# A change to a kernel

A Trainium2 kernel in raw Bass. Each change is traced through the code before it is run; then its result is given, and at the end why.

## The inputs

From the reference program:

~~~python
kernel_name = 'mk_macaron_d1_jaxref_r8_69a2a2'
_drawn_inputs = setup_inputs
def setup_inputs(seed: int=0):
    np.random.seed(seed)
    _w = jnp.asarray
    def _L0_attn_setup():
        import jax, jax.numpy as jnp
        import numpy as np
        COSINE_SIM_SCALE = 8.0
        LN_EPS = 1e-05
        HEADS = 8
        def _l2norm(t, eps=1e-12):
            return t * jax.lax.rsqrt(jnp.sum(t * t, axis=-1, keepdims=True) + eps)
        key = jax.random.key(seed)
        k1, k2, k3 = jax.random.split(key, 3)
        b, n, dim = (2, 256, 128)
        inner = 64
        return {'x': jax.random.normal(k1, (b, n, dim), dtype=jnp.float32), 'ln_w': jnp.ones((dim,), dtype=jnp.float32), 'ln_b': jnp.zeros((dim,), dtype=jnp.float32), 'w_qkv': jax.random.normal(k2, (dim, 3 * inner), dtype=jnp.float32) * 0.02, 'w_out': jax.random.normal(k3, (inner, dim), dtype=jnp.float32) * 0.02}
    _L0_attn_in = _L0_attn_setup()
    def _L0_ffn_setup():
        import jax, jax.numpy as jnp
        import numpy as np
        TEMPERATURE = 0.5
        CAPACITY_FACTOR = 1.25
        TOP_K = 1
        key = jax.random.key(seed)
        ks = jax.random.split(key, 5)
        B, S, D, H, E = (4, 256, 128, 256, 8)
        s = 0.02
        return {'x': jax.random.normal(ks[0], (B, S, D), jnp.float32), 'gate_w': jax.random.normal(ks[1], (E, D), jnp.float32) * s, 'gate_b': jnp.zeros((E,), jnp.float32), 'rms_w': jnp.ones((E,), jnp.float32), 'w1': jax.random.normal(ks[2], (E, D, H), jnp.float32) * s, 'b1': jnp.zeros((E, H), jnp.float32), 'w2': jax.random.normal(ks[3], (E, H, D), jnp.float32) * s, 'b2': jnp.zeros((E, D), jnp.float32)}
    _L0_ffn_in = _L0_ffn_setup()
    _d = {'L0_attn_x': _L0_attn_in['x'], 'L0_attn_ln_w': _L0_attn_in['ln_w'], 'L0_attn_ln_b': _L0_attn_in['ln_b'], 'L0_attn_w_qkv': _L0_attn_in['w_qkv'], 'L0_attn_w_out': _L0_attn_in['w_out'], 'L0_ffn_gate_w': _L0_ffn_in['gate_w'], 'L0_ffn_gate_b': _L0_ffn_in['gate_b'], 'L0_ffn_rms_w': _L0_ffn_in['rms_w'], 'L0_ffn_w1': _L0_ffn_in['w1'], 'L0_ffn_b1': _L0_ffn_in['b1'], 'L0_ffn_w2': _L0_ffn_in['w2'], 'L0_ffn_b2': _L0_ffn_in['b2']}
    _x0 = _d['L0_attn_x']
    _d['L0_attn_x'] = jax.random.normal(jax.random.fold_in(jax.random.key(seed), 1), (2, 1024, 128), dtype=_x0.dtype)
    del _x0
    return _d
def setup_inputs(seed=0):
    import zlib
    import numpy as np
    out = dict(_drawn_inputs(seed))
    spreads = {'L0_attn_ln_w': (1.0, 0.6),
     'L0_attn_ln_b': (0.0, 0.8),
     'L0_ffn_gate_b': (0.0, 0.8),
     'L0_ffn_rms_w': (1.0, 0.6),
     'L0_ffn_b1': (0.0, 0.1),
     'L0_ffn_b2': (0.0, 0.1)}
    factors = {'L0_attn_w_qkv': 4.813, 'L0_attn_w_out': 4.617, 'L0_ffn_gate_w': 8.0}
    for name, (base, spread) in spreads.items():
        noise = np.random.default_rng([zlib.crc32(name.encode()), seed]).standard_normal(out[name].shape)
        drawn = base * np.exp(spread * noise) if base else spread * noise
        out[name] = jnp.asarray(drawn.astype(out[name].dtype))
    for name, factor in factors.items():
        out[name] = (out[name] * factor).astype(out[name].dtype)
    return out
~~~

## The kernel

This version passes the check below. Parts that the changes do not touch are left out, as marked.

~~~python
from contextlib import ExitStack
import concourse.bass as bass
import numpy as np
from concourse import mybir
from concourse.alu_op_type import AluOpType as ALU
P = 128
BATCH, SEQ, DIM = 2, 1024, 128
TOKENS = BATCH * SEQ
TILES = TOKENS // P
GROUP_TILES = 4
GROUP = GROUP_TILES * P
GROUPS = TOKENS // GROUP
# ... lines 13 to 15 left out
PART = CHUNKS * P // WEIGHT_PARTS
WARM_UP = 12
LAG = 3
RING = 4
VECTOR_ROUNDS = ((1, 2, 5, 7, 11, 13, 15), (1, 3, 6, 7, 12, 13, 15))
HEADS, HEAD_DIM = 8, 8
INNER = HEADS * HEAD_DIM
QUADS = 2
ROW = 32
SPREAD = ROW // QUADS
BLOCKS = GROUP // ROW
SCALE = 8.0
# ... lines 28 to 36 stand in the diff
AT = dict(ln_stats=(0, 1), ln_aggregate=3, ln_normalise=(5, 7), ln_transpose=9, ln_copy=9, residual=(0, 1),
          gate_product=3, gate_logits=4, gate_shift=9, gate_tanh=11, gate_weight=12, att_stats=(3, 4),
          att_aggregate=6, att_normalise=(9, 11), att_transpose=14, att_copy=13, att_qkv=15, qk_squares=0,
          qk_copy=1, qk_sums=0, qk_guesses=1, qk_high=10, qk_transpose=12, q_copy=12, k_copy=12)
AT_ZERO = dict(AT, ln_stats=(2, 3), ln_aggregate=4, gate_logits=5)
AT_THIRD = dict(AT, ln_normalise=(6, 7), att_normalise=(10, 11), gate_shift=11, gate_tanh=12, gate_weight=13)
AT_LAST = dict(AT, ln_aggregate=5, ln_copy=7, residual=(0, 0), gate_product=5, gate_shift=11, gate_tanh=12,
               gate_weight=13, att_stats=(3, 4), att_normalise=(8, 9), att_transpose=12, att_copy=12, att_qkv=13,
               qk_copy=1, qk_guesses=1, qk_high=8, qk_transpose=11, q_copy=11, first_scores=12)
AT_FIRST = dict(AT, gate_product=8, gate_logits=8, gate_shift=12, gate_tanh=13, gate_weight=14)
BANK_H, BANK_Y, BANK_LN, BANK_YT, BANK_GATE = 0, 4, 5, 5, 7
BANK_YT_LAST = 6
BANK_QT, BANK_KT = 6, 7
FIRST_BANKS = BANK_LN, BANK_QT
# ... lines 51 to 53 left out
def score_items(q_group):
    full = [[(kt, 0, GROUP, 0)] for kt in range(GROUP_TILES * q_group)]
    d = GROUP_TILES * q_group
    diagonal = [[(d, 0, 512, 0)], [(d + 1, 128, 384, 0), (d + 3, 384, 128, 384)], [(d + 2, 256, 256, 0)]]
    return full + diagonal
def build(nc, x, ln_w, ln_b, w_qkv, w_out, gate_w, gate_b, rms_w, w1, b1, w2, b2, out):
# ... lines 60 to 66 left out
    with ctx:
        def sb(name, shape, dt=f32):
            return ctx.enter_context(nc.sbuf_tensor(name, shape, dt))
        def sem(name):
            return ctx.enter_context(nc.semaphore(name))
# ... lines 72 to 115 left out
        newton = sb("newton", [P, GROUP_TILES, 2 * HEADS])
        qk_raw = sb("qk_raw", [P, GROUP_TILES, 2 * INNER])
        qkn = sb("qkn", [P, 2, GROUP_TILES * HEADS, HEAD_DIM])
        q_stack = sb("q_stack", [P, GROUP_TILES * HEADS, ROW], f16)
        k_stack = sb("k_stack", [P, GROUP_TILES * HEADS, ROW], f16)
# ... lines 121 to 127 stand in the diff
        o_feat = sb("o_feat", [P, GROUP])
        ps = ctx.enter_context(nc.psum_tensor("ps", [P, 8, GROUP], f32))
        x_in = [sem(f"x_in{g}") for g in range(GROUPS)]
        small_in, b2_in, rows_in, wqkv_in, wout_in = (sem(n) for n in ("small_in", "b2_in", "rows_in", "wqkv_in", "wout_in"))
        w1_in = [sem(f"w1_in{k}") for k in range(WEIGHT_PARTS)]
# ... lines 133 to 140 left out
        bn_done, mv_done, var_done, rstd_done, xn_done, ln_t, xf_done = (
            [sem(f"{n}_{kind}") for kind in ("ffn", "att")]
            for n in ("bn_done", "mv_done", "var_done", "rstd_done", "xn_done", "ln_t", "xf_done"))
# ... lines 144 to 149 left out
        y_evac, y_t, resid = sem("y_evac"), sem("y_t"), sem("resid")
        qkv_mm, qkv_copied, sq_done, seed_done, newton_done, qkn_done, hi16_done, stack_done, stack_t, qT_done, kT_done = (
            sem(n) for n in ("qkv_mm", "qkv_copied", "sq_done", "seed_done", "newton_done", "qkn_done", "hi16_done",
                             "stack_done", "stack_t", "qT_done", "kT_done"))
        scores_done, exp_done, mask_done, pv_done = (sem(n) for n in ("scores_done", "exp_done", "mask_done", "pv_done"))
        v_zero = sem("v_zero")
        o_copied, rden_done, o_scaled_done, o_ready = sem("o_copied"), sem("rden_done"), sem("o_scaled_done"), sem("o_ready")
# ... lines 157 to 201 stand in the diff
            return v_ones[:, tiles, 4 * quad:4 * quad + 4, v_part(quad)]
        def vector_rounds(layer, c):
            return c in VECTOR_ROUNDS[layer]
        def rounded_until(layer, F, c):
            first, second = (len(chunks) for chunks in VECTOR_ROUNDS)
            here = sum(i <= c for i in VECTOR_ROUNDS[layer])
            return first * F + here if layer == 0 else second * F + (first - second) * GROUPS + here
        def ffn_groups(eng, layer, group):
            group(0)
            if layer == 0:
                for g in range(1, GROUPS - 1):
                    group(g)
            else:
                with eng.Fori(1, GROUPS - 1) as g:
                    group(g)
            group(GROUPS - 1)
# ... lines 218 to 221 left out
        def v_columns(qkv, quad):
            at = 2 * INNER + INNER // QUADS * quad
            return qkv[:, :, at:at + INNER // QUADS].rearrange("p t (h d) -> p t h d", h=4)
        def zero_fill(eng, tiles, done):
            eng.memset(v_ones[:, tiles, 0:4, HEAD_DIM + 1:ROW], 0.0).then_inc(done, 1)
            eng.memset(v_ones[:, tiles, 4:8, 0:SPREAD], 0.0).then_inc(done, 1)
            eng.memset(v_ones[:, tiles, 4:8, SPREAD + HEAD_DIM + 1:ROW], 0.0).then_inc(done, 1)
# ... lines 229 to 253 left out
        def low_features(eng, g):
            part = ds(g * GROUP, GROUP)
            eng.tensor_tensor(xT_lo[:, part], xf[:, FFN, :], xT_hi[:, part].bitcast(f32), ALU.subtract).then_inc(xT_ready, 1)
        def unit_vectors(eng, p):
            if p < LAST:
                eng.wait_ge(qkv_copied, p + 1)
            else:
                eng.wait_ge(job_emptied, job_number["qkv", 1] + 1)
# ... lines 262 to 282 left out
        def _(sp):
# ... lines 284 to 315 left out
            for g in range(GROUPS):
                for tiles in (halves if g == LAST else (range(GROUP_TILES),)):
                    t0, t1 = 4 * g + tiles[0], 4 * g + tiles[-1] + 1
                    sp.wait_ge(resid, GROUP_TILES * GROUPS + t1)
                    sp.dma_start(out_d[:, t0:t1, :], x_sb[:, t0:t1, :]).then_inc(out_stored, 16)
            sp.wait_ge(out_stored, 16 * (GROUPS + 1))
        @block.tensor
        def _(pe):
            def ln_transpose(kind, n, others):
# ... lines 325 to 327 left out
                pe.wait_ge(xf_done[kind], n)
                pe.wait_ge(xf_done[1 - kind], others)
                for i in range(GROUP_TILES):
                    if at_start:
                        pe.wait_ge(xn_done[kind], i + 1)
                    bank = FIRST_BANKS[i // 2] if at_start else BANK_LN
# ... lines 334 to 337 left out
            def gate_product(F):
                pe.wait_ge(xf_done[FFN], F + 1)
# ... lines 340 to 344 left out
            def up(layer, F, c, g):
# ... lines 346 to 348 left out
                bank = ps[:, BANK_H + c % RING, :]
# ... lines 350 to 365 left out
                pe.matmul(bank, w1_hi[:, w], xT_lo[:, cols_g], start=False, stop=True).then_inc(up_done, 1)
# ... lines 367 to 382 left out
            def y_transposes(F, bank=BANK_YT, ln_groups=GROUPS, att_groups=LAST):
                pe.wait_ge(y_evac, F + 1)
                if bank == BANK_LN:
                    pe.wait_ge(xf_done[FFN], ln_groups)
                    if att_groups:
                        pe.wait_ge(xf_done[ATT], att_groups)
                else:
                    pe.wait_ge(qkv_copied, LAST)
                for i in range(GROUP_TILES):
                    m = pe.transpose(ps[:, bank, P * i:P * i + P], yT[:, P * i:P * i + P], ident[:, :])
                m.then_inc(y_t, 1)
            def ffn_group(layer, g):
                F = GROUPS * layer + g
                last = isinstance(g, int) and g == LAST
                first = isinstance(g, int) and g == 0
                operands = layer == 0
                at = schedule(layer, g)
                for c in range(CHUNKS):
# ... lines 401 to 406 left out
                    if c == 0:
                        if layer or not first:
                            pe.wait_ge(y_evac, F)
                        down(layer, F, 0)
                        if not first:
                            y_transposes(F - 1, ln_groups=F + 1, att_groups=g - 1 if operands else LAST)
                    if layer == 1 and first and c == 3:
                        fill(len(jobs) - 1)
                    if c == at["gate_product"]:
                        if operands and g >= 3:
                            pe.wait_ge(kT_done, g - 2)
                        if operands and g >= 2:
                            pe.wait_ge(qkv_copied, g - 1)
                        if layer == 1 and first:
                            pe.wait_ge(job_emptied, len(jobs))
                        gate_product(F)
                    if operands and last and c == at["first_scores"]:
                        pe.wait_ge(qT_done, 1)
                        pe.wait_ge(kT_done, 1)
                        pe.wait_ge(gelu_done, CHUNKS * GROUPS - 2)
                        scores(0)
                    if c == at["ln_transpose"] and not last:
                        if layer or not first:
                            pe.wait_ge(resid, GROUP_TILES * F)
                        ln_transpose(FFN, F + 1, max(g - 1, 0) if layer == 0 else LAST)
                    if operands and g >= 2 and c == at["qk_transpose"]:
                        stack_transposes(g - 2)
                    if operands and g >= 1 and c == at["att_transpose"]:
                        pe.wait_ge(resid, GROUP_TILES * F)
# ... lines 436 to 442 stand in the diff
            def qkv_products(p):
                if p == 0:
                    pe.wait_ge(wqkv_in, 16)
                pe.wait_ge(xf_done[ATT], p + 1)
                if p == LAST - 1:
                    pe.wait_ge(qT_done, p)
                else:
                    pe.wait_ge(gate_logits_done, p + 2)
                    pe.wait_ge(qT_done, p)
                    pe.wait_ge(kT_done, p)
                for i in range(GROUP_TILES):
                    m = pe.matmul(ps[:, qkv_banks(p)[i // 2], 192 * (i % 2):192 * (i % 2) + 192], xf[:, ATT, P * i:P * i + P],
                                  wqkv_sb[:, :], start=True, stop=True)
                m.then_inc(qkv_mm, 1)
            def transpose_stack(stack, bank):
                dst = ps[:, bank, :].bitcast(f16)
                for quad in range(QUADS):
                    for i in range(GROUP_TILES):
                        src = stack[:, HEADS * i + 4 * quad:HEADS * i + 4 * quad + 4, :].rearrange("p h r -> p (h r)")
                        m = pe.transpose(dst[:, GROUP * quad + P * i:GROUP * quad + P * i + P], src, ident16[:, :])
                return m
            def stack_transposes(p):
                pe.wait_ge(stack_done, 2 * p + 2)
                pe.wait_ge(qkv_copied, p + 1)
                pe.wait_ge(gate_logits_done, p + 3)
                pe.wait_ge(qT_done, p)
# ... lines 469 to 509 stand in the diff
                bank = ps[:, job_bank(n), :]
                if n:
                    pe.wait_ge(job_emptied, n)
                if n == 0 or pair_of_job(n) != pair_of_job(n - 1):
                    pe.wait_ge(o_copied, pair_of_job(n))
                tiles = [slice(P * i, P * i + P) for i in range(GROUP_TILES)]
                if kind in ("q_stack", "k_stack"):
                    pe.wait_ge(stack_done, 2 * arg + 2)
                    m = transpose_stack(q_stack if kind == "q_stack" else k_stack, job_bank(n))
                elif kind in ("ln", "ffn_ln"):
                    norm = ATT if kind == "ln" else FFN
                    pe.wait_ge(xn_done[norm], GROUP_TILES * (LAST + 1 if kind == "ln" else GROUPS + 1))
                    for i, tile in enumerate(tiles):
                        m = pe.transpose(bank[:, tile], xn[:, norm, i, :], ident[:, :])
                elif kind == "qkv":
                    for i in halves[arg]:
                        m = pe.matmul(bank[:, 192 * (i % 2):192 * (i % 2) + 192], xf[:, ATT, tiles[i]], wqkv_sb[:, :],
                                      start=True, stop=True)
                elif kind == "project":
                    pair, half = arg
                    pe.wait_ge(o_ready, pair + 1)
                    for tile in tiles if half is None else [tiles[i] for i in halves[half]]:
                        m = pe.matmul(bank[:, tile], o_feat[:, tile], wout_sb[:, :], start=True, stop=True)
                m.then_inc(job_filled, 1)
            def keep_busy(times):
                for _ in range(times):
                    pe.matmul(ps[:, BANK_H + RING - 1, 0:P], ones[:, :], ones[:, :], start=True, stop=True)
# ... lines 537 to 540 left out
            pe.transpose(ps[:, BANK_GATE, 0:SMALL], small[:, :], ident[0:SMALL, 0:SMALL])
            pe.wait_ge(b2_in, 16)
            pe.matmul(ps[:, BANK_GATE, COL_B2:COL_B2 + 1], b2_sb[:, :], ones[0:EXPERTS, 0:1],
                      start=True, stop=True).then_inc(small_t, 1)
            keep_busy(2)
            ln_transpose(FFN, 0, 0)
            keep_busy(2)
            for c in range(LAG):
                up(0, 0, c, 0)
# ... lines 550 to 584 stand in the diff
                if half == 0:
                    pe.wait_ge(xf_done[FFN], 2 * GROUPS)
                for i in halves[half]:
                    m = pe.transpose(ps[:, bank, P * i:P * i + P], yT[:, P * i:P * i + P], ident[:, :])
                m.then_inc(y_t, 1)
        @block.scalar
        def _(act):
            def ffn_features(layer, F, g):
                act.wait_ge(ln_t[FFN], F + 1 - layer)
                act.wait_ge(xT_ready, F)
                act.wait_ge(gate_mm, F)
                nc.scalar.activation(xf[:, FFN, :], ps[:, BANK_LN, :], ACT.Copy).then_inc(xf_done[FFN], 1)
                act.wait_ge(xf_done[FFN], F + 1)
                nc.scalar.activation(xT_hi[:, ds(g * GROUP, GROUP)], xf[:, FFN, :], ACT.Copy).then_inc(hi_done, 1)
            def affine_features(p):
                act.wait_ge(ln_t[ATT], p + 1)
                act.wait_ge(qkv_mm, p)
                nc.scalar.activation(xf[:, ATT, :], ps[:, BANK_LN, :], ACT.Identity, bias=cols[:, COL_LNB:COL_LNB + 1],
                                     scale=cols[:, COL_LNW:COL_LNW + 1]).then_inc(xf_done[ATT], 1)
            def qkv_halves(p):
                return [(half, ps[:, qkv_banks(p)[half], 0:384].rearrange("p (t c) -> p t c", t=2)) for half in range(2)]
# ... lines 606 to 610 left out
            def copy_qkv(p):
# ... lines 612 to 617 left out
                for half, qkv in qkv_halves(p):
                    for quad in range(QUADS):
                        last = nc.scalar.activation(v_of(slice(4 * p + 2 * half, 4 * p + 2 * half + 2), quad),
                                                    v_columns(qkv, quad), ACT.Copy)
                last.then_inc(qkv_copied, 1)
            def copy_k(p):
                act.wait_ge(stack_t, p + 1)
                nc.scalar.activation(kT[:, :, GROUP * p:GROUP * p + GROUP],
                                     ps[:, BANK_KT, :].bitcast(f16).rearrange("p (a q) -> p a q", a=QUADS),
                                     ACT.Copy).then_inc(kT_done, 1)
# ... lines 628 to 636 left out
            def gelu(layer, F, c):
                n = CHUNKS * F + c
                act.wait_ge(up_done, n + 1)
                slot = c % RING
                bias = cols[:, COL_B1 + c:COL_B1 + c + 1]
                if not (isinstance(n, int) and n < RING):
                    act.wait_ge(split_done, n - RING + 1)
                    act.wait_ge(down_done, n - RING + 1)
                first = nc.scalar.activation(h[:, slot, :], ps[:, BANK_H + slot, :], ACT.Gelu, bias=bias)
                if not vector_rounds(layer, c):
# ... lines 647 to 659 stand in the diff
                if not (isinstance(F, int) and F == 0):
                    act.wait_ge(y_t, F)
                at_end = isinstance(F, int) and F == 2 * GROUPS - 1
                width = GROUP // 2 if at_end else GROUP
                for q0 in range(0, GROUP, width):
                    nc.scalar.activation(yT[:, q0:q0 + width], ps[:, BANK_Y, q0:q0 + width], ACT.Identity,
                                         bias=cols[:, COL_B2:COL_B2 + 1]).then_inc(y_evac, 1)
            def ffn_group(layer, g):
                F = GROUPS * layer + g
                last = isinstance(g, int) and g == GROUPS - 1
                first = isinstance(g, int) and g == 0
                operands = layer == 0
                at = schedule(layer, g)
                for c in range(CHUNKS):
                    if layer == 0 and first and c in (2, 5):
                        weight_hi(2 + c // 5)
                    if operands and last and c == CHUNKS - LAG + 1:
                        nc.scalar.activation(table_use[:, 1:2], ones[:, 0:1], ACT.Exp)
                    if operands and c == CHUNKS - 1 and last:
                        exp_scores(0)
                        exp_scores(1)
# ... lines 681 to 697 left out
                    if c == at["ln_copy"] and not last:
# ... lines 699 to 701 left out
            def weight_hi(k):
                part = slice(PART * k, PART * k + PART)
                act.wait_ge(w2_in[k], 16)
                nc.scalar.activation(w2_hi[:, part], w2_raw[:, part], ACT.Copy).then_inc(w2_hi_ready, 1)
# ... lines 706 to 709 left out
            nc.scalar.activation(xT_hi[:, 0:GROUP // 2], ps[:, BANK_LN, 0:GROUP // 2], ACT.Copy).then_inc(first_half_hi, 1)
            act.wait_ge(ln_t[FFN], 1)
            nc.scalar.activation(xT_hi[:, GROUP // 2:GROUP], ps[:, FIRST_BANKS[1], GROUP // 2:GROUP], ACT.Copy).then_inc(hi_done, 1)
# ... lines 713 to 715 left out
            for half in range(2):
                part = slice(GROUP // 2 * half, GROUP // 2 * half + GROUP // 2)
                copied = nc.scalar.activation(xf[:, FFN, part], ps[:, FIRST_BANKS[half], part], ACT.Copy)
            copied.then_inc(xf_done[FFN], 1)
            gelu(0, 0, 1)
# ... lines 721 to 728 stand in the diff
        @block.vector
        def _(dve):
            def x_tile(g, i):
                return x_sb[:, ds(4 * g + i, 1), :].rearrange("p a d -> p (a d)")
            def stats(kind, g, tiles):
# ... lines 734 to 781 left out
            def split(layer, F, c):
                n = CHUNKS * F + c
                slot = c % RING
# ... lines 785 to 787 left out
                if vector_rounds(layer, c):
                    dve.tensor_copy(h_hi[:, slot, :], h[:, slot, :]).then_inc(h_hi_done, 1)
# ... lines 790 to 817 left out
            def copy_k(p):
                dve.wait_ge(stack_t, p + 1)
                dve.tensor_copy(kT[:, :, GROUP * p:GROUP * p + GROUP],
                                ps[:, BANK_KT, :].bitcast(f16).rearrange("p (a q) -> p a q", a=QUADS)).then_inc(kT_done, 1)
            def copy_qkv(p):
# ... lines 823 to 827 left out
                for half, qkv in enumerate(halves_qkv):
                    for quad in range(QUADS):
                        last = dve.tensor_copy(v_of(slice(4 * p + 2 * half, 4 * p + 2 * half + 2), quad), v_columns(qkv, quad))
                last.then_inc(qkv_copied, 1)
            def own_squares(p):
                if p == LAST:
                    dve.wait_ge(job_emptied, job_number["qkv", 1] + 1)
                else:
                    dve.wait_ge(qkv_copied, p + 1)
                dve.tensor_tensor(sq[:, :, :], qk_raw[:, :, :], qk_raw[:, :, :], ALU.mult).then_inc(sq_done, 2)
            def stacks(p):
                dve.wait_ge(qkn_done, 2 * p + 2)
                if p == LAST:
                    dve.wait_ge(job_filled, job_number["k_stack", p - 1] + 1)
# ... lines 842 to 846 left out
            def copy_q(p):
                dve.wait_ge(stack_t, p + 1)
                dve.tensor_copy(qT[:, :, GROUP * p:GROUP * p + GROUP],
                                ps[:, BANK_QT, :].bitcast(f16).rearrange("p (a q) -> p a q", a=QUADS)).then_inc(qT_done, 1)
            def ffn_group(layer, g):
                F = GROUPS * layer + g
                last = isinstance(g, int) and g == LAST
                first = isinstance(g, int) and g == 0
                operands = layer == 0
                at = schedule(layer, g)
                for c in range(CHUNKS):
                    if c == at["ln_aggregate"] and not last:
                        wait_stats(FFN, F + 1)
# ... lines 860 to 903 left out
                    if layer == 1 and first:
# ... lines 905 to 908 left out
                        if c == 4:
                            dve.wait_ge(job_emptied, len(jobs))
# ... lines 911 to 918 left out
            def first_stats(F):
                stats(FFN, 0, range(GROUP_TILES))
                wait_stats(FFN, F)
                aggregate(FFN)
            def first_halves():
                for half, landed in enumerate((x_in_first, x_in[0])):
                    dve.wait_ge(landed, 16)
                    stats(FFN, 0, halves[half])
                    dve.wait_ge(bn_done[FFN], 2 * half + 2)
                    aggregate(FFN, halves[half])
            def weight_parts(k):
                part = slice(PART * k, PART * k + PART)
                dve.wait_ge(w1_in[k], 16)
                dve.tensor_copy(w1_hi[:, part], w1_raw[:, part]).then_inc(w1_hi_ready, 1)
                dve.wait_ge(w1_hi_ready, k + 1)
# ... lines 934 to 940 stand in the diff
                dve.reciprocal(rden[:, :, :], split_rows[:, :, :, HEAD_DIM]).then_inc(rden_done, 1)
                dve.wait_ge(rden_done, pair + 1)
                if pair == 0:
                    dve.wait_ge(o_zero, 1)
                dve.tensor_tensor(o_scaled[:, :, :].rearrange("p b (q s) -> p b q s", q=QUADS)[:, :, :, 0:HEAD_DIM],
                                  split_rows[:, :, :, 0:HEAD_DIM],
                                  rden[:, :, :].unsqueeze(3).to_broadcast([P, BLOCKS, QUADS, HEAD_DIM]),
                                  ALU.mult).then_inc(o_scaled_done, 1)
                dve.wait_ge(o_scaled_done, pair + 1)
                if pair:
                    dve.wait_ge(job_filled, job_number["project", (pair - 1, 1)] + 1)
                dve.transpose(o_feat[:, :], o_scaled[:, :, :].rearrange("p b r -> p (b r)")).then_inc(o_ready, 1)
            def empty(n):
                _, kind, arg = jobs[n]
                bank = ps[:, job_bank(n), :]
                dve.wait_ge(job_filled, n + 1)
                if kind == "q_stack":
                    dve.tensor_copy(qT[:, :, GROUP * arg:GROUP * arg + GROUP],
                                    bank.bitcast(f16).rearrange("p (a q) -> p a q", a=QUADS)).then_inc(job_emptied, 1)
                elif kind == "k_stack":
                    dve.tensor_copy(kT[:, :, GROUP * arg:GROUP * arg + GROUP], bank.bitcast(f16).rearrange("p (a q) -> p a q", a=QUADS)).then_inc(job_emptied, 1)
                elif kind == "ln":
                    dve.wait_ge(qkv_mm, LAST)
                    dve.tensor_scalar(xf[:, ATT, :], bank, cols[:, COL_LNW:COL_LNW + 1], cols[:, COL_LNB:COL_LNB + 1],
                                      ALU.mult, ALU.add).then_inc(job_emptied, 1)
                elif kind == "qkv":
# ... lines 967 to 970 left out
                    for quad in range(QUADS):
                        last = dve.tensor_copy(v_of(slice(t0, t0 + 2), quad), v_columns(qkv, quad))
                    last.then_inc(job_emptied, 1)
                elif kind == "ffn_ln":
                    dve.wait_ge(gate_mm, GROUPS)
                    dve.tensor_copy(xf[:, FFN, :], bank).then_inc(xf_done[FFN], 1)
                    dve.wait_ge(xf_done[FFN], GROUPS + 1)
                    dve.tensor_copy(xT_hi[:, 0:GROUP], bank).then_inc(job_emptied, 1)
                elif kind == "project":
                    pair, half = arg
                    b, qg, _ = units[QUADS * pair]
                    t0 = SEQ // P * b + GROUP_TILES * qg
                    first, end = (0, GROUP_TILES) if half is None else (halves[half][0], halves[half][1] + 1)
                    xi = x_sb[:, t0 + first:t0 + end, :].rearrange("p t d -> p (t d)")
                    dve.tensor_tensor(xi, bank[:, P * first:P * end], xi, ALU.add).then_inc(job_emptied, 1)
# ... lines 986 to 991 left out
            dve.tensor_copy(cols[:, :], ps[:, BANK_GATE, 0:SMALL + 1]).then_inc(cols_ready, 1)
            for half, rounded in enumerate((first_half_hi, hi_done)):
                part = slice(GROUP // 2 * half, GROUP // 2 * half + GROUP // 2)
# ... lines 995 to 1002 left out
            dve.wait_ge(resid, GROUP_TILES * GROUPS)
# ... lines 1004 to 1008 left out
            for n, (at, kind, arg) in enumerate(jobs[:-1]):
# ... lines 1010 to 1016 left out
                if (kind, arg) == ("project", (0, 1)):
                    stacks(LAST - 1)
                    dve.wait_ge(job_emptied, n + 1)
# ... lines 1020 to 1029 left out
                if kind == "ffn_ln":
                    dve.wait_ge(job_emptied, n + 1)
                    low_features(dve, 0)
            dve.wait_ge(job_emptied, len(jobs) - 1)
# ... lines 1034 to 1039 left out
        def _(pool):
# ... lines 1041 to 1045 left out
            def ln_once(n):
                pool.wait_ge(mv_done[FFN], GROUP_TILES * n + GROUP_TILES)
                add_eps(FFN, mean_var[:, FFN, :, 1])
                pool.wait_ge(var_done[FFN], n + 1)
                pool.wait_ge(xn_done[FFN], GROUP_TILES * n)
                power(rstd[:, FFN, :], var_eps[:, FFN, :]).then_inc(rstd_done[FFN], 1)
# ... lines 1052 to 1061 left out
            def ffn_group(layer, g):
                F = GROUPS * layer + g
                last = isinstance(g, int) and g == LAST
# ... lines 1065 to 1084 left out
            pool.affine_select(ident[:, :], ones[:, :], [[1, P]], ALU.is_equal, 0.0, base=0,
                               channel_multiplier=-1).then_inc(const_ready, 1)
            pool.memset(stack_words(q_stack), 0.0).then_inc(const_self, 1)
            pool.memset(stack_words(k_stack), 0.0).then_inc(const_self, 1)
            pool.memset(wout_sb[:, :], 0.0).then_inc(const_self, 1)
            for quad in range(QUADS):
                one = SPREAD * quad + HEAD_DIM
                pool.memset(v_ones[:, :, 4 * quad:4 * quad + 4, one:one + 1], 1.0).then_inc(const_self, 1)
            zero_fill(pool, slice(TILES // 2, TILES), const_self)
            ln_once(0)
            for k in range(4):
                part = slice(PART * k, PART * k + PART)
                pool.wait_ge(w2_hi_ready, k + 1)
                if k == 0:
                    pool.wait_ge(xn_done[FFN], GROUP_TILES)
                pool.tensor_tensor(w2_lo[:, part], w2_raw[:, part], w2_hi[:, part].bitcast(f32),
                                   ALU.subtract).then_inc(w2_ready, 1)
            ffn_group(0, 0)
            pool.wait_ge(const_ready, 1)
# ... lines 1104 to 1120 stand in the diff
           "L0_ffn_rms_w", "L0_ffn_w1", "L0_ffn_b1", "L0_ffn_w2", "L0_ffn_b2"]
def kernel(**inputs):
    import concourse.bacc as bacc
    from concourse.bass_utils import run_bass_kernel_spmd
    nc = bacc.Bacc("TRN2", target_bir_lowering=False, num_devices=1)
    arrays, args = {}, []
    for name in _INPUTS:
        a = np.ascontiguousarray(inputs[name])
        arrays[f"in_{name}"] = a
        args.append(nc.dram_tensor(f"in_{name}", a.shape, mybir.dt.from_np(a.dtype), kind="ExternalInput").ap())
    out = nc.dram_tensor("out_x", (BATCH, SEQ, DIM), mybir.dt.float32, kind="ExternalOutput").ap()
    build(nc, *args, out)
    return run_bass_kernel_spmd(nc, [arrays], core_ids=[0]).results[0]["out_x"]
~~~

## The check

Each version is built for the chip and then run in the instruction-level simulator with its race detector on. The run must end, and the outputs must be finite and agree with the reference within bounds. A version can fail by a data race, a semaphore race, a deadlock, NaN or inf, wrong values, a read of memory that it has not written, or a refusal by the build. The simulator fills memory that was never written with NaN and refuses most reads of bytes that still belong to an earlier tile.

## Change 1, to the kernel above

~~~diff
--- before.py
+++ after.py
@@ -28,9 +28,10 @@
 LN_EPS = 1e-5
 L2_EPS = 1e-12
 RMS_EPS = float(np.finfo(np.float32).eps)
-S_SETS = 3
-P_SLOTS = 8
-PV_LAG = 3
+SET = 3
+P_SETS = 5
+EARLY_SETS = 3
+PV_LAG, PV_LAG_MASKED = 3, 4
 FFN, ATT = 0, 1
 Q_GROUPS = SEQ // GROUP
 LAST = GROUPS - 1
@@ -121,7 +122,7 @@
         qT = sb("qT", [P, QUADS, TOKENS], f16)
         kT = sb("kT", [P, QUADS, TOKENS], f16)
         v_ones = sb("v_ones", [P, TILES, HEADS, ROW])
-        probs = sb("probs", [P, P_SLOTS, 2, GROUP])
+        probs = sb("probs", [P, P_SETS, SET, GROUP])
         o_blocks = sb("o_blocks", [P, BLOCKS, ROW])
         o_scaled = sb("o_scaled", [P, BLOCKS, ROW])
         rden = sb("rden", [P, BLOCKS, QUADS])
@@ -157,45 +158,81 @@
         o_zero = sem("o_zero")
         job_filled, job_emptied = sem("job_filled"), sem("job_emptied")
         units = [(b, qg, quad) for b in range(BATCH) for qg in range(Q_GROUPS) for quad in range(QUADS)]
-        steps = []
-        for u, (b, qg, quad) in enumerate(units):
+        pairs = len(units) // QUADS
+        slots, steps = [], []
+        for pair in range(pairs):
+            b, qg, _ = units[QUADS * pair]
             items = score_items(qg)
             for k, item in enumerate(items):
-                for pair in range(2):
-                    steps.append(dict(unit=u, b=b, qg=qg, quad=quad, pair=pair, item=item, first=(k == 0),
-                                      last=(k == len(items) - 1), local=k,
-                                      diagonal=any(kt >= GROUP_TILES * qg for kt, *_ in item)))
+                width = sum(w for _, _, w, _ in item)
+                together = width < GROUP
+                diagonal = any(kt >= GROUP_TILES * qg for kt, *_ in item)
+                first_slot = len(slots)
+                for quads in ([range(QUADS)] if together else [[quad] for quad in range(QUADS)]):
+                    for j in range(4):
+                        slots.append(dict(pair=pair, b=b, qg=qg, item=item, diagonal=diagonal, j=j, opens=(k == 0),
+                                          heads=[(quad, width * n) for n, quad in enumerate(quads)]))
+                for quad in range(QUADS):
+                    steps.append(dict(pair=pair, b=b, quad=quad, item=item, diagonal=diagonal,
+                                      slot=first_slot if together else first_slot + 4 * quad,
+                                      base=width * quad if together else 0,
+                                      opens=(k == 0 and quad == 0),
+                                      closes=(k == len(items) - 1 and quad == QUADS - 1)))
+        quad_steps = len(steps)
+        sizes = [2] * EARLY_SETS
+        sizes += [SET] * ((len(slots) - sum(sizes)) // SET - 1) + [2, 1]
+        assert sum(sizes) == len(slots)
+        first_slot = [sum(sizes[:n]) for n in range(len(sizes))]
+        set_of_slot = [n for n, size in enumerate(sizes) for _ in range(size)]
+        slots_of = [range(first_slot[n], first_slot[n] + sizes[n]) for n in range(len(sizes))]
+        def set_bank(n):
+            return 2 * (n % 2) if n < EARLY_SETS else SET * (n % 2)
+        def banks_free_after(n):
+            mine = range(set_bank(n), set_bank(n) + sizes[n])
+            users = [m for m in range(n) if any(bank in mine for bank in range(set_bank(m), set_bank(m) + sizes[m]))]
+            return max(users) + 1 if users else 0
+        def steps_reading(n):
+            return [k for k, st in enumerate(steps) if any(set_of_slot[st["slot"] + j] == n for j in range(4))]
+        def mask_regions(n):
+            regions = []
+            for i, slot in enumerate(slots_of[n]):
+                if not slots[slot]["diagonal"]:
+                    continue
+                starts = sorted(at + base for _, base in slots[slot]["heads"] for *_, at in slots[slot]["item"])
+                if regions and regions[-1][2] == starts and regions[-1][1] == i:
+                    regions[-1][1] = i + 1
+                else:
+                    regions.append([i, i + 1, starts])
+            return regions
         masks_until, n_masks = [], 0
-        for st in steps:
-            n_masks += len(st["item"]) if st["diagonal"] else 0
+        for n in range(len(sizes)):
+            n_masks += sum(len(starts) for _, _, starts in mask_regions(n))
             masks_until.append(n_masks)
-        quad_steps = len(steps) // 2
-        quads_until_unit = [max(i for i, st in enumerate(steps) if st["unit"] == u) // 2 + 1 for u in range(len(units))]
-        last_quad = [n - 1 for n in quads_until_unit]
+        last_set = [set_of_slot[st["slot"] + 3] for st in steps]
+        turn_of_step = [last_set[k] + (PV_LAG_MASKED if st["diagonal"] else PV_LAG) for k, st in enumerate(steps)]
+        turn_of_step = [max(turn_of_step[:k + 1]) for k in range(quad_steps)]
+        steps_until_pair = [sum(st["pair"] <= pair for st in steps) for pair in range(pairs)]
+        last_mask_of_pair = [max(n for n in range(len(sizes)) if any(slots[i]["pair"] == pair and slots[i]["diagonal"] for i in slots_of[n]))
+                             for pair in range(pairs)]
         halves = ((0, 1), (2, 3))
         SEED_OPS = 4
-        pairs = len(units) // QUADS
-        first_of_pair = [0] + [quads_until_unit[QUADS * i - 1] for i in range(1, pairs)]
+        first_of_pair = [0] + steps_until_pair[:-1]
         q1, q2, q3 = first_of_pair[1:]
         jobs = [(q1, "ln", LAST), (q1 + 1, "project", (0, 0)), (q1 + 2, "project", (0, 1)),
                 (q1 + 5, "qkv", 0), (q1 + 6, "qkv", 1), (q1 + 7, "q_stack", LAST - 1), (q1 + 8, "k_stack", LAST - 1),
-                (q1 + 12, "q_stack", LAST), (q2 + 1, "k_stack", LAST),
+                (q1 + 12, "q_stack", LAST), (q1 + 13, "k_stack", LAST),
                 (q2 + 4, "project", (1, 0)), (q2 + 5, "project", (1, 1)),
                 (q3 + 1, "project", (2, 0)), (q3 + 2, "project", (2, 1)), (q3 + 5, "ffn_ln", 0),
                 (quad_steps, "project", (pairs - 1, None))]
         assert len({at for at, *_ in jobs}) == len(jobs)
         job_number = {(kind, arg): n for n, (_, kind, arg) in enumerate(jobs)}
-        def score_set(s):
-            return s % 2 if s < 4 else (s - 2) % S_SETS
-        def set_reader(s):
-            return s - 2 if s in (2, 3) else None if s == 4 or s < 2 else s - S_SETS
         def output_bank(pair):
             return 7 - pair % 2
         def job_bank(n):
             at = jobs[n][0]
-            return 13 - output_bank(steps[2 * min(at, quad_steps - 1)]["unit"] // QUADS)
+            return 13 - output_bank(steps[min(at, quad_steps - 1)]["pair"])
         def pair_of_job(n):
-            return steps[2 * min(jobs[n][0], quad_steps - 1)]["unit"] // QUADS
+            return steps[min(jobs[n][0], quad_steps - 1)]["pair"]
         def v_part(quad):
             return slice(SPREAD * quad, SPREAD * quad + HEAD_DIM)
         def v_of(tiles, quad):
@@ -436,7 +473,7 @@
                         ln_transpose(ATT, g - 1, min(g + 2, GROUPS))
                     if operands and g >= 1 and c == at["att_qkv"]:
                         qkv_products(g - 1)
-                    if operands and last and c >= at["att_qkv"]:
+                    if operands and last and 0 <= c - at["att_qkv"] < EARLY_SETS - 1:
                         if c == at["att_qkv"]:
                             pe.wait_ge(gelu_done, CHUNKS * GROUPS)
                         scores(1 + c - at["att_qkv"])
@@ -469,41 +506,46 @@
                 pe.wait_ge(kT_done, p)
                 transpose_stack(q_stack, BANK_QT)
                 transpose_stack(k_stack, BANK_KT).then_inc(stack_t, 1)
-            def scores(s):
-                st = steps[s]
-                if set_reader(s) is not None:
-                    pe.wait_ge(exp_done, set_reader(s) + 1)
-                for kt, q0, width, at in st["item"]:
-                    k0 = SEQ * st["b"] + P * kt
-                    qc = SEQ * st["b"] + GROUP * st["qg"] + q0
-                    for hd in range(2):
-                        j = 2 * st["pair"] + hd
-                        rows = slice(ROW * j, ROW * j + ROW)
-                        m = pe.matmul(ps[:, 2 * score_set(s) + hd, at:at + width], kT[rows, st["quad"], k0:k0 + P],
-                                      qT[rows, st["quad"], qc:qc + width], start=True, stop=True)
+            def scores(n):
+                if banks_free_after(n):
+                    pe.wait_ge(exp_done, banks_free_after(n))
+                parts = max(len(slots[i]["item"]) * len(slots[i]["heads"]) for i in slots_of[n])
+                for part in range(parts):
+                    for i in slots_of[n]:
+                        slot = slots[i]
+                        pieces = [(quad, base, piece) for quad, base in slot["heads"] for piece in slot["item"]]
+                        if part >= len(pieces):
+                            continue
+                        quad, base, (kt, q0, width, at) = pieces[part]
+                        k0 = SEQ * slot["b"] + P * kt
+                        qc = SEQ * slot["b"] + GROUP * slot["qg"] + q0
+                        rows = slice(ROW * slot["j"], ROW * slot["j"] + ROW)
+                        bank = set_bank(n) + i - first_slot[n]
+                        m = pe.matmul(ps[:, bank, base + at:base + at + width], kT[rows, quad, k0:k0 + P],
+                                      qT[rows, quad, qc:qc + width], start=True, stop=True)
                 m.then_inc(scores_done, 1)
             def pv(k):
-                s = 2 * k
-                st = steps[s]
-                pair = st["unit"] // QUADS
+                st = steps[k]
+                pair = st["pair"]
                 bank = output_bank(pair)
-                opens, closes = st["first"] and st["quad"] == 0, st["last"] and st["quad"] == QUADS - 1
-                if opens and pair == 0:
+                if st["opens"] and pair == 0:
                     pe.wait_ge(kT_done, LAST - 1)
-                if opens and pair == 1:
+                if st["opens"] and pair == 1:
                     pe.wait_ge(resid, GROUP_TILES * GROUPS)
-                if opens and pair > 1:
+                if st["opens"] and pair > 1:
                     pe.wait_ge(job_emptied, sum(at < k for at, *_ in jobs))
                 if st["diagonal"]:
-                    pe.wait_ge(mask_done, masks_until[s + 1])
+                    pe.wait_ge(mask_done, masks_until[last_set[k]])
                 else:
-                    pe.wait_ge(exp_done, s + 2)
+                    pe.wait_ge(exp_done, last_set[k] + 1)
                 for n, (kt, q0, width, at) in enumerate(st["item"]):
                     for j in range(4):
+                        slot = st["slot"] + j
+                        held = probs[:, set_of_slot[slot] % P_SETS, slot - first_slot[set_of_slot[slot]], :]
                         m = pe.matmul(ps[ROW * j:ROW * j + ROW, bank, q0:q0 + width],
                                       v_ones[:, SEQ // P * st["b"] + kt, 4 * st["quad"] + j, :],
-                                      probs[:, (s + j // 2) % P_SLOTS, j % 2, at:at + width],
-                                      start=(opens and n == 0), stop=(closes and n == len(st["item"]) - 1))
+                                      held[:, st["base"] + at:st["base"] + at + width],
+                                      start=(st["opens"] and n == 0), stop=(st["closes"] and n == len(st["item"]) - 1))
                 m.then_inc(pv_done, 1)
             def fill(n):
                 _, kind, arg = jobs[n]
@@ -550,35 +592,32 @@
             ffn_groups(nc.tensor, 0, lambda g: ffn_group(0, g))
             pe.wait_ge(qT_done, 2)
             pe.wait_ge(wout_in, 16 * HEADS)
-            next_job = 0
-            for k in range(quad_steps + PV_LAG):
-                if k < quad_steps:
-                    st = steps[2 * k]
-                    if st["first"]:
-                        p = Q_GROUPS * st["b"] + st["qg"]
-                        if p < GROUPS // 2:
-                            pe.wait_ge(kT_done, p + 1)
-                        else:
-                            pe.wait_ge(job_emptied, job_number["k_stack", p] + 1)
-                    for s in (2 * k, 2 * k + 1):
-                        if s < 4:
-                            continue
-                        if s == 4:
-                            pe.wait_ge(qkv_copied, LAST)
-                            pe.wait_ge(y_evac, GROUPS)
-                            pe.wait_ge(xf_done[FFN], GROUPS)
-                        scores(s)
-                    if k == 0:
-                        y_transposes(LAST, BANK_YT_LAST)
-                if k >= PV_LAG:
-                    if k == quad_steps + PV_LAG - 1:
+            y_transposes(LAST, BANK_YT_LAST)
+            next_job, next_step = 0, 0
+            for n in range(EARLY_SETS, max(turn_of_step) + 1):
+                if n == EARLY_SETS:
+                    pe.wait_ge(qkv_copied, LAST)
+                    pe.wait_ge(y_evac, GROUPS)
+                    pe.wait_ge(xf_done[FFN], GROUPS)
+                if n < len(sizes):
+                    for i in slots_of[n]:
+                        if slots[i]["opens"] and slots[i]["j"] == 0:
+                            p = Q_GROUPS * slots[i]["b"] + slots[i]["qg"]
+                            if p < GROUPS // 2:
+                                pe.wait_ge(kT_done, p + 1)
+                            else:
+                                pe.wait_ge(job_emptied, job_number["k_stack", p] + 1)
+                    scores(n)
+                while next_step < quad_steps and turn_of_step[next_step] == n:
+                    if next_step == quad_steps - QUADS:
+                        pe.wait_ge(exp_done, len(sizes) - 1)
                         for c in range(LAG):
-                            pe.wait_ge(exp_done, len(steps) - 2 + c // 2 + 1)
                             up(1, GROUPS, c, 0)
-                    pv(k - PV_LAG)
-                    if jobs[next_job][0] == k - PV_LAG:
+                    pv(next_step)
+                    if jobs[next_job][0] == next_step:
                         fill(next_job)
                         next_job += 1
+                    next_step += 1
             ffn_groups(nc.tensor, 1, lambda g: ffn_group(1, g))
             for half, bank in enumerate((BANK_YT, BANK_YT_LAST)):
                 pe.wait_ge(y_evac, 2 * GROUPS + half)
@@ -647,13 +686,12 @@
                     nc.scalar.activation(h_hi[:, slot, :], ps[:, BANK_H + slot, :], ACT.Gelu, bias=bias).then_inc(gelu_done, 1)
                 else:
                     first.then_inc(gelu_done, 1)
-            def exp_scores(s):
-                act.wait_ge(scores_done, s + 1)
-                if s >= P_SLOTS:
-                    act.wait_ge(pv_done, (s - P_SLOTS) // 2 + 1)
-                width = sum(w for _, _, w, _ in steps[s]["item"])
-                bank = 2 * score_set(s)
-                nc.scalar.activation(probs[:, s % P_SLOTS, :, 0:width], ps[:, bank:bank + 2, 0:width], ACT.Exp,
+            def exp_scores(n):
+                act.wait_ge(scores_done, n + 1)
+                if n >= P_SETS:
+                    act.wait_ge(pv_done, max(steps_reading(n - P_SETS)) + 1)
+                bank = set_bank(n)
+                nc.scalar.activation(probs[:, n % P_SETS, 0:sizes[n], :], ps[:, bank:bank + sizes[n], :], ACT.Exp,
                                      scale=SCALE).then_inc(exp_done, 1)
             def evacuate_y(F):
                 act.wait_ge(down_done, CHUNKS * F + CHUNKS)
@@ -721,8 +759,8 @@
             gelu(0, 0, 2)
             weight_hi(1)
             ffn_groups(nc.scalar, 0, lambda g: ffn_group(0, g))
-            for s in range(2, len(steps)):
-                exp_scores(s)
+            for n in range(2, len(sizes)):
+                exp_scores(n)
             for c in range(LAG):
                 gelu(1, GROUPS, c)
             ffn_groups(nc.scalar, 1, lambda g: ffn_group(1, g))
@@ -934,7 +972,7 @@
                 dve.tensor_tensor(w1_lo[:, part], w1_raw[:, part], w1_hi[:, part].bitcast(f32),
                                   ALU.subtract).then_inc(w1_ready, 1)
             def output(pair):
-                dve.wait_ge(pv_done, quads_until_unit[QUADS * pair + QUADS - 1])
+                dve.wait_ge(pv_done, steps_until_pair[pair])
                 dve.transpose(o_blocks[:, :, :].rearrange("p b r -> p (b r)"), ps[:, output_bank(pair), :]).then_inc(o_copied, 1)
                 dve.wait_ge(o_copied, pair + 1)
                 split_rows = o_blocks[:, :, :].rearrange("p b (q s) -> p b q s", q=QUADS)
@@ -1104,17 +1142,18 @@
             pool.tensor_copy(ident16[:, :], ident[:, :]).then_inc(const_ready, 1)
             for g in range(1, GROUPS):
                 ffn_group(0, g)
-            for s, st in enumerate(steps):
-                if not st["diagonal"]:
+            for n in range(len(sizes)):
+                if not mask_regions(n):
                     continue
-                pool.wait_ge(exp_done, s + 1)
-                for _, _, _, at in st["item"]:
-                    region = probs[:, s % P_SLOTS, :, at:at + P]
-                    pool.affine_select(region, region, [[0, 2], [1, P]], ALU.is_ge, 0.0, base=0,
-                                       channel_multiplier=-1).then_inc(mask_done, 1)
-                if s == 5:
+                pool.wait_ge(exp_done, n + 1)
+                for i0, i1, starts in mask_regions(n):
+                    for at in starts:
+                        region = probs[:, n % P_SETS, i0:i1, at:at + P]
+                        pool.affine_select(region, region, [[0, i1 - i0], [1, P]], ALU.is_ge, 0.0, base=0,
+                                           channel_multiplier=-1).then_inc(mask_done, 1)
+                if n == EARLY_SETS:
                     ln_twice(LAST)
-                if s == 2 * last_quad[3] + 1:
+                if n == last_mask_of_pair[1]:
                     ln_once(GROUPS)
             ffn_groups(nc.gpsimd, 1, lambda g: ffn_group(1, g))
 _INPUTS = ["L0_attn_x", "L0_attn_ln_w", "L0_attn_ln_b", "L0_attn_w_qkv", "L0_attn_w_out", "L0_ffn_gate_w", "L0_ffn_gate_b",
~~~

### Trace

1. Hunks in order.
- Constants: `S_SETS`, `P_SLOTS` go; `SET=3`, `P_SETS=5`, `EARLY_SETS=3` and lags 3/4 arrive.
- `probs` becomes `[P, 5, 3, 512]`.
- Tables: slots, steps, set sizes, bank map, mask counts, turns. Job `k_stack LAST` moves from `q2 + 1` to `q1 + 13`.
- PE group: early scores stop after set 2.
- `scores`, `pv`: now indexed by set and by step.
- PE main loop: runs by turn; `y_transposes` moves ahead of it; the tail wait becomes one `exp_done`.
- ACT: `exp_scores` per set. DVE: `output` wait. Pool: masks per set, `ln_twice`/`ln_once` triggers.

2. Tables. A pair with qg=0 has items of width 512, 512, 256, giving 8+8+4 = 20 slots and 6 steps. qg=1 gives 32+20 = 52 slots and 14 steps. Totals are 144 slots and 40 steps. `sizes` is 2,2,2, then 45 threes, then 2,1: 6+135+3 = 144, so the assert holds, with 50 sets. `steps_until_pair` = 6, 20, 26, 40, so q1=6, q2=20, q3=26. `probs` takes 30720 B per partition against 32768 before, so space shrinks.

3. Do score banks collide? Sets 0,1,2 use banks 0-1, 2-3, 0-1. Set 3 uses 3-5, set 4 uses 0-2, then they alternate. `banks_free_after`: set 2 waits exp 1; set 3 shares bank 3 with set 1 and waits 2; set 4 waits 3; set 5 waits 4. Jobs and outputs hold 6 and 7. Banks 4 and 5 were `BANK_Y` and `BANK_LN`; the waits `qkv_copied LAST`, `y_evac GROUPS`, `xf_done GROUPS` precede `scores(3)`, their first score use. Closed.

4. Early sets. With `att_qkv=13`, `scores(0)` runs at c=12 after `gelu_done` 62, which frees banks 0,1 (chunks 12,13). `scores(1)` at c=13 waits 64. `scores(2)` at c=14 waits `exp_done` 1, which ACT produces at c=15 from `scores_done` 1; ACT's second exp needs set 1, already issued. No cycle is printed there.

5. Can two row tiles write one bank together? Each slot has one `j` and one bank, and three consecutive slots have distinct `j`. The second piece of a slot keeps the same rows. The Trainium skill's PSUM page makes different row tiles in one bank the collision case; that does not arise within a set, and between sets the `exp_done` waits of step 3 order the writes. A second `start=True` in the bank clears bits, not data, and nothing accumulates. The increment sits on the last matmul issued, and the TensorE page says matmuls complete in program order.

6. Does exp read unwritten columns? Item 0 fills 512; item 1 fills 0..383 and 384..511; item 2 fills 0..255 for quad 0 and 256..511 for quad 1. All 512 columns are written. Sizes 2 and 1 at the end slice `bank:bank + sizes[n]`. A three-bank ScalarE read has 1536 elements, within that engine's listed 4K PSUM free dimension.

7. `pv` addressing. Step 1 has slots 4..7: set 2 indices 0,1 and set 3 indices 0,1. `set_of_slot % 5` and `slot - first_slot[...]` match what exp writes. Item 2 uses base 256 for quad 1, as `heads` does. The opening item is 512 wide in both shapes, so `start` covers the bank in each quadrant; `closes` falls on the pair's last step.

8. Masks. Starts are [0], [0,384], [0,256]; each is the first 128 columns of a piece beginning at its own diagonal tile. Increments per region equal `len(starts)`, as `masks_until` counts. Pattern `[[0, i1 - i0],[1, P]]` matches the region shape. A diagonal `pv` waits for masks through `last_set`, and Pool had waited `exp_done` for that set.

9. Can reuse of `probs` race or deadlock? `exp(n)` waits for the last step reading set n-5. That step ends by set n-4, so its turn is at most n even with lag 4 and the running maximum. Set 0: step 0, turn 5, for exp 5. Set 2: step 1 (last set 3), turn 7, for exp 7. Middle, set 19: slots 54..56, last reader step 15 (56..59, last set 20), turn 24, for exp 24. Set 44: slots 129..131, read by step 35 (128..131, last set 44), turn 48, for exp 49. PE at turn n first needs exp n-2, then a pv whose masks concern sets at most n-4 (plain steps n-3). No cycle. Masks of set n-5 precede the pv steps that read them, so the overwrite is ordered after Pool too.

10. Turns at the end: step 36 ends in set 46, turn 50; step 37 in 47, turn 51; steps 38,39 in 49, turn 53. The loop reaches 53, and turns never decrease.

11. Tail. Before pv(38), `exp_done` 49 covers sets 0..48, and the three `up` calls use banks 0..2. Is bank 3, held by set 49, free for the next `up`? pv(38) is diagonal and waits `masks_until[49]`; Pool waited `exp_done` 50 first. The next `up` follows that pv. Closed.

12. Operand groups. Pair 1 opens at slot 20, set 7, behind `kT_done` 2 and `qT_done` 2. Pair 2 opens at slot 72, set 25, and waits for job 6, filled after step 14 (slots 52..55, set 19), turn 23. Pair 3 opens at slot 92, set 31, and waits for job 8. At the old place, step 21 ends in set 27 and has turn 31, behind `scores(31)`: that would lock. At the new place, step 19 ends in set 24, turn 28. Closed by `(q1 + 13, "k_stack", LAST)`.

13. The moved job. Its bank is 13-6 = 7. `job_emptied` 8 and `stack_done` 8 are what it needs, the latter already required by job 7. pv(20) opens bank 7 and waits `sum(at < 20)` = 9 jobs, covering it. pv(26) waits 11. The DVE loop's `output` call sites are left out. Calling `output(1)` before this empty would still be safe, since pv(19) precedes the fill; calling it before project (1,0) is safe too.

14. Pool triggers. Set 3 is masked, so `ln_twice(LAST)` runs. pv(2) now needs set 4's masks, after it; its input follows `resid` 16, whose transposes PE issues before the loop, and `dve.wait_ge(resid, ...)` stands ahead of the job loop. `last_mask_of_pair[1]` is set 24 (slots 69..71), the end of pair 1 as before. pv(19) needs no later mask.

15. `y_transposes(LAST, 6)` now leads the loop. Its bank was read by the qT copies, awaited by `qT_done` 2, and by any qkv copy, awaited by `qkv_copied`. pv in bank 6 waits `resid` 16.

16. Forecast: a pass. The riskiest access is exp overwriting a `probs` set whose last reader runs one set later; `pv_done, max(steps_reading(n - P_SETS)) + 1`, with turns bounded by n, closes it. The remaining risk lies in left-out DVE lines that schedule `output` around the moved job.

Verdict before the run: it passes the check (chance of passing: 85 in 100).

### Result

The version passed the check. It also gave the right result on a Trainium2 chip.

## Why change 1 passed

A near version deadlocked:

~~~text
DeadlockException: Deadlock detected!
simulate(): machine quiescent with 23 timeline(s) still parked — deadlock:
  core 0 I-1232: parked on SemWait { wait: SyncWait { sync_type: semaphore, id: 182, ant_name: Some("job_emptied"), wait_mode: sem_ge_imm, wait_value: Some(9), wait_reg: None }, receive_overhead_ns: 12 }
  core 0 I-2538: parked on SemWait { wait: SyncWait { sync_type: semaphore, id: 171, ant_name: Some("scores_done"), wait_mode: sem_ge_imm, wait_value: Some(32), wait_reg: None }, receive_overhead_ns: 4 }
[cut]
~~~

From that version to this one:

~~~diff
--- before.py
+++ after.py
@@ -221,5 +221,5 @@
         jobs = [(q1, "ln", LAST), (q1 + 1, "project", (0, 0)), (q1 + 2, "project", (0, 1)),
                 (q1 + 5, "qkv", 0), (q1 + 6, "qkv", 1), (q1 + 7, "q_stack", LAST - 1), (q1 + 8, "k_stack", LAST - 1),
-                (q1 + 12, "q_stack", LAST), (q2 + 1, "k_stack", LAST),
+                (q1 + 12, "q_stack", LAST), (q1 + 13, "k_stack", LAST),
                 (q2 + 4, "project", (1, 0)), (q2 + 5, "project", (1, 1)),
                 (q3 + 1, "project", (2, 0)), (q3 + 2, "project", (2, 1)), (q3 + 5, "ffn_ln", 0),
~~~

The fragile place is where the second batch's K operand meets the score schedule. Pair 3 opens at slot 92, in set 31 (slots 90 to 92). Before `scores(31)`, PE waits `job_emptied, job_number["k_stack", p] + 1`, which is 9. PE must therefore have filled job 8 in an earlier turn.

In this version job 8 sits at `q1 + 13`, step 19. That step reads slots 68 to 71 and ends in set 24. Its turn is 24 + 4 = 28, so `fill` is issued three turns ahead.

The near version has `(q2 + 1, "k_stack", LAST)`, step 21. It reads slots 76 to 79, ends in set 27, is diagonal and gets turn 31. Within a turn `scores(n)` comes before the `while` that calls `pv` and `fill`. PE waits for a job that only its own later instruction fills. The message fits: `job_emptied` at 9, and `scores_done` at 32, which is `exp_scores(31)` waiting for set 31. What decides it is the order of these lines in the code, because PE works through one instruction stream in order.

The kernel before the change could keep `q2 + 1`: pair 3 opened at k = 26, while step 21 ran at k = 24 under `PV_LAG = 3`.

The trace in hindsight. The forecast was right. Step 12 decided it: it placed pair 3 at slot 92, set 31, found turn 31 for step 21 and turn 28 for step 19, and named the lock that the near version's run then showed. Recounting the slots, sets, turns, bank waits and job counts gives the same values.



Step 13 rested in part on left-out lines, the call sites of `output` on DVE, and said so. The passing run settles that doubt for the simulator, and the right result on the chip agrees with it. Step 4's claim about the early sets also held.

To carry over. When a software-pipelined loop gets a new lag or set size, recompute for each interleaved job the turn in which it is filled, and check that it is strictly earlier than the turn whose scores wait for it on the same in-order queue.
